# A change to a kernel

A Trainium2 kernel in raw Bass. Each change is traced through the code before it is run; then its result is given, and at the end why.

## The inputs

From the reference program:

~~~python
kernel_name = 'mk_seq_postln_d1_jaxref_r4_69a562'
_drawn_inputs = setup_inputs
def setup_inputs(seed: int=0):
    np.random.seed(seed)
    _w = jnp.asarray
    def _L0_attn_setup():
        import jax, jax.numpy as jnp
        import numpy as np
        B, L, D = (2, 512, 256)
        H, HD = (16, 64)
        LD = 64
        key = jax.random.key(seed)
        ks = jax.random.split(key, 6)
        s = lambda fan_in: 1.0 / np.sqrt(fan_in)
        x_bld = jax.random.normal(ks[0], (B, L, D), dtype=jnp.float32)
        Wq = jax.random.normal(ks[1], (D, H, HD), dtype=jnp.float32) * s(D)
        Wkv_down = jax.random.normal(ks[2], (D, LD), dtype=jnp.float32) * s(D)
        Wk_up = jax.random.normal(ks[3], (LD, H, HD), dtype=jnp.float32) * s(LD)
        Wv_up = jax.random.normal(ks[4], (LD, H, HD), dtype=jnp.float32) * s(LD)
        Wout = jax.random.normal(ks[5], (H, HD, D), dtype=jnp.float32) * s(H * HD)
        return {'x_bld': x_bld, 'Wq': Wq, 'Wkv_down': Wkv_down, 'Wk_up': Wk_up, 'Wv_up': Wv_up, 'Wout': Wout}
    _L0_attn_in = _L0_attn_setup()
    def _L0_ffn_setup():
        import math
        import jax, jax.numpy as jnp
        import numpy as np
        CAPACITY_FACTOR = 1.25
        key = jax.random.key(seed)
        ks = jax.random.split(key, 5)
        B, S, H, F, E = (4, 1024, 256, 256, 32)
        scale_in = 1.0 / math.sqrt(H)
        scale_mid = 1.0 / math.sqrt(F)
        return {'x': jax.random.normal(ks[0], (B, S, H), dtype=jnp.float32), 'w_router': jax.random.normal(ks[1], (H, E), dtype=jnp.float32) * scale_in, 'w_gate': jax.random.normal(ks[2], (E, H, F), dtype=jnp.float32) * scale_in, 'w_up': jax.random.normal(ks[3], (E, H, F), dtype=jnp.float32) * scale_in, 'w_down': jax.random.normal(ks[4], (E, F, H), dtype=jnp.float32) * scale_mid}
    _L0_ffn_in = _L0_ffn_setup()
    _d = {'L0_attn_x_bld': _L0_attn_in['x_bld'], 'L0_attn_Wq': _L0_attn_in['Wq'], 'L0_attn_Wkv_down': _L0_attn_in['Wkv_down'], 'L0_attn_Wk_up': _L0_attn_in['Wk_up'], 'L0_attn_Wv_up': _L0_attn_in['Wv_up'], 'L0_attn_Wout': _L0_attn_in['Wout'], 'L0_ffn_w_router': _L0_ffn_in['w_router'], 'L0_ffn_w_gate': _L0_ffn_in['w_gate'], 'L0_ffn_w_up': _L0_ffn_in['w_up'], 'L0_ffn_w_down': _L0_ffn_in['w_down']}
    _x0 = _d['L0_attn_x_bld']
    _d['L0_attn_x_bld'] = jax.random.normal(jax.random.fold_in(jax.random.key(seed), 1), (8, 1024, 256), dtype=_x0.dtype)
    del _x0
    return _d
def setup_inputs(seed=0):
    import zlib
    import numpy as np
    out = dict(_drawn_inputs(seed))
    spreads = {}
    factors = {}
    for name, (base, spread) in spreads.items():
        noise = np.random.default_rng([zlib.crc32(name.encode()), seed]).standard_normal(out[name].shape)
        drawn = base * np.exp(spread * noise) if base else spread * noise
        out[name] = jnp.asarray(drawn.astype(out[name].dtype))
    for name, factor in factors.items():
        out[name] = (out[name] * factor).astype(out[name].dtype)
    return out
~~~

## The kernel

This version passes the check below. Parts that the changes do not touch are left out, as marked.

~~~python
import math
from contextlib import ExitStack
import numpy as np
import concourse.bass as bass
from concourse import mybir
ALU = mybir.AluOpType
ACT = mybir.ActivationFunctionType
AX = mybir.AxisListType
F32 = mybir.dt.float32
F32R = mybir.dt.float32r
BF16 = mybir.dt.bfloat16
I32 = mybir.dt.int32
P = 128
BANK = 512
EPS = 1e-5
MASKED = -1e30
FAR = 2.0 ** 22
def build_layer(nc, x, Wq, Wkv, Wk_up, Wv_up, Wout, w_router, w_gate, w_up, w_down, out):
    B, L, D = x.shape
    _, H, HD = Wq.shape
    LD = Wkv.shape[1]
    E, _, F = w_gate.shape
    T = B * L
    C = int(math.ceil(1.25 * T / E))
    NT = L // P
    NPAIR = H // 2
    KD = D // P
    KF = F // P
    HPB = BANK // P
    assert HD == 64 and LD == 64 and KD == 2 and KF == 2 and NT == 8 and D == 256 and C <= BANK
    SLOTS = E * C
    W = D + 2
    GATE, TOKEN = D, D + 1
    BLOCKS = [(r, min(P, C - r)) for r in range(0, C, P)]
    NB = len(BLOCKS)
    AHEAD = 8
    assert E % AHEAD == 0
    PAIRS = B * NPAIR
    NSLOT = 12
    SLOT = [(0, j) for j in range(HPB)] + [(1, j) for j in range(NT)]
    first_query = lambda t: P * max(0, SLOT[t][1] - HPB * SLOT[t][0])
    on_diagonal = lambda t: SLOT[t][1] >= HPB * SLOT[t][0]
    UNITS = ([(h, i, 0) for i in range(HPB) for h in range(2)]
             + [(h, i, k) for i in range(HPB, NT) for k in range(2) for h in range(2)])
    NU = len(UNITS)
    UNITS_AT = [range(2 * t, 2 * t + 2) for t in range(NSLOT)]
    assert NU == 2 * NSLOT
    kept_by = lambda n: n // NSLOT * NT + sum(on_diagonal(t) for t in range(n % NSLOT + 1))
    NPROBS = 6
    NHEADS = NPAIR + 1
    NADD = 11
    ADDS_OF = [2, 2, 3, 4, 5, 5, 6, 7, 8, 9, 10, 11]
    slots_x = nc.dram_tensor("slots_x", [SLOTS, W], F32, kind="Internal").ap()
# ... lines 54 to 56 left out
    with ExitStack() as ctx:
        def sb(name, shape, dt=F32, stack=ctx):
            return stack.enter_context(nc.sbuf_tensor(name, shape, dt))
        def sem(name):
            return ctx.enter_context(nc.semaphore(name))
        turned_ps = [ctx.enter_context(nc.psum_tensor(f"turned_ps{i}", [P, 2, BANK], F32)) for i in range(2)]
        row_ps = [ctx.enter_context(nc.psum_tensor(f"row_ps{i}", [P, BANK], F32)) for i in range(2)]
        value_ps = ctx.enter_context(nc.psum_tensor("value_ps", [P, BANK], F32))
        misc_ps = ctx.enter_context(nc.psum_tensor("misc_ps", [P, BANK], F32))
        ident = sb("ident", [P, P])
        stat6 = sb("stat6", [P, 16, 6])
# ... lines 68 to 71 left out
        attn = ExitStack()
# ... lines 73 to 76 left out
        ones_f = sb("ones_f", [P, LD], F32, attn)
# ... lines 78 to 87 left out
        fold_v = sb("fold_v", [P, NPAIR, D], F32, attn)
        q_hl = [sb(f"q_hl{i}", [P, 2, L], F32R, attn) for i in range(2)]
        q_max = sb("q_max", [LD + 1, 2, 2, BANK], F32R, attn)
        probs = sb("probs", [P, NPROBS, 2, BANK], F32, attn)
        sums = [sb(f"sums{c}", [P, 2, BANK], F32, attn) for c in range(2)]
        unit_max = sb("unit_max", [P, NT, 2], F32, attn)
        neg_max = [sb(f"neg_max{c}", [P, NT], F32, attn) for c in range(2)]
        max_rows = [sb(f"max_rows{c}", [NT, P], F32R, attn) for c in range(2)]
        sums_cols = sb("sums_cols", [P, BANK], F32, attn)
        rinv = sb("rinv", [P, BANK // 32], F32, attn)
        rinv_rows = [sb(f"rinv_rows{c}", [P, BANK], F32, attn) for c in range(2)]
        headsT = sb("headsT", [P, NHEADS, L], F32, attn)
        x1 = sb("x1", [P, NT, W], F32, attn)
        x1T = sb("x1T", [P, KD, L], F32, attn)
        lat_full = x1T[0:LD, 0, :]
        token_i = sb("token_i", [P, NT], I32, attn)
        token_f = sb("token_f", [P, NT], F32, attn)
        alone = sb("alone", [P, 3, NT], F32, attn)
        wkv2 = sb("wkv2", [P, KD, 2 * LD], F32, attn)
# ... lines 107 to 118 left out
        at = [0]
        def carve(cols):
            at[0] += cols
            return room[:, at[0] - cols:at[0]]
# ... lines 123 to 129 left out
        ZR = 2
# ... lines 131 to 147 left out
        misc_full = sem("misc_full")
# ... lines 149 to 164 left out
        added = sem("added")
        kept = sem("kept")
        inverse_done = sem("inverse_done")
        inverse_rows = sem("inverse_rows")
        normalised = sem("normalised")
# ... lines 170 to 193 left out
        ex_sent = [sem(f"ex_sent{i}") for i in range(4)]
        FIRST_USES = ([("wqT", c) for c in range(4)] + [("wkT", 0), ("wvT", 0)]
                      + [("A", h, kd) for h in range(2) for kd in range(KD)]
                      + [("V", h, c) for h in range(2) for c in range(4)]
                      + [("xT", 0, c) for c in (0, 2, 1, 3)] + [("lat", 0, hf) for hf in range(2)]
                      + [("q", 0, 0), ("q", 0, 1), ("q", 1, 0), ("keys", 0)])
        FIRST = {u: i for i, u in enumerate(FIRST_USES)}
        first_bank = lambda n: turned_ps[n // 2 % 2][:, n % 2, :]
        EARLY, LATE = {}, {}
        for gp in range(PAIRS):
            b, p = divmod(gp, NPAIR)
            late = {t: [] for t in range(NSLOT)}
            late[0].append(("maxT", gp, 1))
            if gp + 1 < PAIRS:
                late[1].append(("q", gp + 1, 1))
                EARLY[gp, 4] = [("maxT", gp + 1, 0)]
            if gp:
                late[4].append(("sums", gp - 1, 1))
            late[6].append(("sums", gp, 0))
            if gp + 2 < PAIRS:
                late[9 if p == NPAIR - 2 else 8].append(("q", gp + 2, 0))
            if b and p == 0:
                for i, t in enumerate((3, 5, 7, 10, 11)):
                    late[t].append(("proj", b - 1, i))
            if b and p == 1:
                for i, t in enumerate((3, 5, 7)):
                    late[t].append(("proj", b - 1, 5 + i))
                for kd in range(KD):
                    late[10 + kd].append(("x1T", b - 1, 0, kd))
            if b and p == 2:
                for kd in range(KD):
                    late[3 + 2 * kd].append(("x1T", b - 1, 1, kd))
                late[7].append(("logits", b - 1))
            if b and p == 3:
                late[3].append(("pos", b - 1))
            if b + 1 < B and p == NPAIR - 2:
                for t, c in zip((3, 5, 7, 8), (0, 2, 1, 3)):
                    late[t].append(("xT", b + 1, c))
                late[10].append(("lat", b + 1, 0))
                late[11].append(("lat", b + 1, 1))
            if b + 1 < B and p == NPAIR - 1:
                late[5].append(("keys", b + 1))
            for t in range(NSLOT):
                LATE[gp, t] = late[t]
        LAST = B - 1
        ENDING = ([("sums", PAIRS - 1, 1)] + [("proj", LAST, i) for i in range(NT)]
                  + [("x1T", LAST, hf, kd) for hf in range(2) for kd in range(KD)] + [("logits", LAST), ("pos", LAST)])
        MISC_USES = [("maxT", 0, 0)]
        for gp in range(PAIRS):
            for t in range(NSLOT):
                MISC_USES += EARLY.get((gp, t), []) + LATE[gp, t]
        MISC_USES += ENDING
        MISC = {u: i for i, u in enumerate(MISC_USES)}
        assert len(MISC) == len(MISC_USES)
        def wait_full(eng, use):
            if use in FIRST:
                eng.wait_ge(first_full, FIRST[use] + 1)
                return first_bank(FIRST[use])
            eng.wait_ge(misc_full, MISC[use] + 1)
            return misc_ps[:, :]
        def free_of(use):
            return first_free[FIRST[use] % 4] if use in FIRST else misc_free
        def wait_emptied(eng, use):
            if use in FIRST:
                eng.wait_ge(first_free[FIRST[use] % 4], FIRST[use] // 4 + 1)
            else:
                eng.wait_ge(misc_free, MISC[use] + 1)
        def y_use(e, n):
            return (e * NB + n) % 2, (e * NB + n) // 2
        ex_ring = [row_ps[0], row_ps[1], value_ps, misc_ps]
        NCONST = 17
        block = ctx.enter_context(nc.Block())
        @block.sync
        def _(sp):
# ... lines 268 to 280 left out
            def load_q_max(gp, c):
                cols = slice(c * BANK, (c + 1) * BANK)
                sp.wait_ge(q_hi_done, 2 * gp + c + 1)
                for h in range(2):
                    sp.dma_start(q_max[0:LD, c, h, :].bitcast(F32), q_hl[gp % 2][h * LD:(h + 1) * LD, h, cols].bitcast(F32)
                                 ).then_inc(q_max_loaded[c], 16)
                wait_emptied(sp, ("maxT", gp, c))
                sp.dma_start(q_max[LD:LD + 1, c, :, :].rearrange("p h q -> p (h q)").bitcast(F32),
                             max_rows[c][:, :].bitcast(F32)).then_inc(q_max_loaded[c], 16)
# ... lines 290 to 304 left out
            sp.wait_ge(alone_ready, B)
            sp.dma_start(out_tiles[LAST], x_in[LAST % 2][:, :, :]).then_inc(alone_stored, 16)
            sp.wait_ge(sent, 16 * NT * B)
            sp.wait_ge(routed, B)
            sp.wait_ge(misc_free, len(MISC))
            sp.wait_ge(gate_exp, B)
            sp.wait_ge(alone_stored, 16 * B)
            def load_expert(e):
                k = e % AHEAD
                for m, w in enumerate((w_gate, w_up, w_down)):
                    sp.dma_start(ex_w[k][:, m], w[e].rearrange("(k p) f -> p k f", p=P)).then_inc(ex_loaded[k], 16)
                for n, (r0, nr) in enumerate(BLOCKS):
                    sp.dma_start(ex_x[0:nr, k, n, :], slots_x[e * C + r0:e * C + r0 + nr, :]).then_inc(ex_loaded[k], 16)
# ... lines 318 to 324 left out
        def _(pool):
# ... lines 326 to 331 left out
            nc.gpsimd.memset(future[:, :], 0.0).then_inc(const_ready, 1)
            nc.gpsimd.memset(ones_f[:, :], 1.0).then_inc(const_ready, 1)
            nc.gpsimd.memset(before_bf[:, :], 1.0).then_inc(const_ready, 1)
            nc.gpsimd.memset(ones_bf[:, :], 1.0).then_inc(const_ready, 1)
            nc.gpsimd.memset(minus_half[:, :], -0.5).then_inc(const_ready, 1)
            nc.gpsimd.iota(expert_i[:, :], [[1, E]], base=-E, channel_multiplier=0).then_inc(const_ready, 1)
            pool.wait_ge(const_ready, 12)
            nc.gpsimd.affine_select(out=ident[:, :], in_=ident[:, :], pattern=[[-1, P]], compare_op=ALU.not_equal,
                                    fill=1.0, base=0, channel_multiplier=1).then_inc(const_ready, 1)
# ... lines 341 to 346 left out
            nc.gpsimd.tensor_copy(token_f[:, :], token_i[:, :]).then_inc(const_ready, 1)
            pool.wait_ge(w_loaded, 16 * 7)
            nc.gpsimd.tensor_copy(wkv_hi[:, :, :], wkv2[:, :, :]).then_inc(wkv_split, 1)
            pool.wait_ge(wkv_split, 1)
            nc.gpsimd.tensor_tensor(wkv_lo[:, :, :], wkv2[:, :, :], wkv_hi[:, :, :].bitcast(F32), ALU.subtract
                                    ).then_inc(wkv_split, 1)
            pool.wait_ge(zeroed, 16 * (SLOTS // (ZR * P)))
            def keep_past(gp, t):
                n = gp * NSLOT + t
                q0 = first_query(t)
                block = probs[:, n % NPROBS, :, q0:q0 + P]
                pool.wait_ge(exp_done, n + 1)
                nc.gpsimd.affine_select(out=block, in_=block, pattern=[[0, 2], [1, P]], compare_op=ALU.is_ge, fill=0.0,
                                        base=0, channel_multiplier=-1).then_inc(kept, 1)
            def add_probs(gp, t):
                c, j = SLOT[t]
                n = gp * NSLOT + t
                now = probs[:, n % NPROBS]
                q0 = first_query(t)
                pool.wait_ge(exp_done, n + 1)
                if on_diagonal(t):
                    pool.wait_ge(kept, kept_by(n))
                if c == 0 and j == 0:
                    if gp:
                        pool.wait_ge(misc_full, MISC["sums", gp - 1, 0] + 1)
                    nc.gpsimd.tensor_copy(sums[0][:, :, 0:P], now[:, :, 0:P]).then_inc(added, 1)
                elif j == 1:
                    if c == 1 and gp:
                        pool.wait_ge(misc_full, MISC["sums", gp - 1, 1] + 1)
                    before = probs[:, (n - 1) % NPROBS]
                    nc.gpsimd.tensor_tensor(sums[c][:, :, q0:BANK], before[:, :, q0:BANK], now[:, :, q0:BANK], ALU.add
                                            ).then_inc(added, 1)
                elif j > 1:
                    pool.wait_ge(added, gp * NADD + ADDS_OF[t] - 1)
                    nc.gpsimd.tensor_tensor(sums[c][:, :, q0:BANK], sums[c][:, :, q0:BANK], now[:, :, q0:BANK], ALU.add
                                            ).then_inc(added, 1)
            def divide(gp, c):
                dst = headsT[:, gp % NHEADS, c * BANK:(c + 1) * BANK]
                pool.wait_ge(value_free, 2 * gp + c + 1)
                pool.wait_ge(inverse_rows, 2 * gp + c + 1)
                nc.gpsimd.tensor_tensor(dst, dst, rinv_rows[c][:, :], ALU.mult).then_inc(normalised, 1)
            def roots(b, hf):
                tiles = slice(hf * HPB, (hf + 1) * HPB)
                pool.wait_ge(var_ready, b * 2 + hf + 1)
                nc.gpsimd.tensor_tensor(rstd[:, tiles], var_eps[:, tiles], minus_half[:, tiles], ALU.pow
                                        ).then_inc(rstd_ready, 1)
                pool.wait_ge(rstd_ready, b * 2 + hf + 1)
                nc.gpsimd.tensor_tensor(alone[:, 0, tiles], rstd[:, tiles], rstd[:, tiles], ALU.mult
                                        ).then_inc(alone_step, 1)
                pool.wait_ge(alone_step, b * 6 + hf * 3 + 1)
                nc.gpsimd.tensor_tensor(alone[:, 0, tiles], alone[:, 0, tiles], mean_var[:, tiles, 1], ALU.mult
                                        ).then_inc(alone_step, 1)
                pool.wait_ge(alone_step, b * 6 + hf * 3 + 2)
                nc.gpsimd.tensor_scalar(alone[:, 1, tiles], alone[:, 0, tiles], EPS / 4, None, ALU.add
                                        ).then_inc(alone_step, 1)
                pool.wait_ge(alone_step, b * 6 + hf * 3 + 3)
                nc.gpsimd.tensor_tensor(alone[:, 2, tiles], alone[:, 1, tiles], minus_half[:, tiles], ALU.pow
                                        ).then_inc(alone_scale, 1)
            def send(b, i):
                pool.wait_ge(send_ready, b + 1)
                nc.gpsimd.indirect_dma_start(
                    out=slots_x, out_offset=bass.IndirectOffsetOnAxis(ap=send_idx[:, i:i + 1], axis=0),
                    in_=x1[:, i, :], in_offset=None, bounds_check=SLOTS - 1, oob_is_err=False).then_inc(sent, 16)
            for gp in range(PAIRS):
                b, p = divmod(gp, NPAIR)
                for t in range(NSLOT):
                    if on_diagonal(t):
                        keep_past(gp, t)
                    if gp + t:
                        add_probs(*divmod(gp * NSLOT + t - 1, NSLOT))
                    if gp and t == 0:
                        divide(gp - 1, 0)
                    if gp and t == 6:
                        divide(gp - 1, 1)
                    if b and (p, t) in ((1, 0), (2, 0)):
                        roots(b - 1, p - 1)
                    if b and p in (4, 5) and t < HPB:
                        send(b - 1, (p - 4) * HPB + t)
            add_probs(PAIRS - 1, NSLOT - 1)
            for c in range(2):
                divide(PAIRS - 1, c)
            for hf in range(2):
                roots(LAST, hf)
            for i in range(NT):
                send(LAST, i)
            pool.wait_ge(sent, 16 * NT * B)
            pool.wait_ge(alone_stored, 16 * B)
            def root(e):
                part = slice(e % 4 * NB, (e % 4 + 1) * NB)
                pool.wait_ge(var_ready, 2 * B + e + 1)
                nc.gpsimd.tensor_tensor(rstd[:, part], var_eps[:, part], minus_half[:, part], ALU.pow
                                        ).then_inc(rstd_ready, 1)
                pool.wait_ge(rstd_ready, 2 * B + e + 1)
                nc.gpsimd.tensor_tensor(shift[:, part], neg_mean[:, part], rstd[:, part], ALU.mult
                                        ).then_inc(shift_ready, 1)
            def send_back(e):
                pool.wait_ge(ex_o_ready, e + 1)
                for n, (r0, nr) in enumerate(BLOCKS):
                    nc.gpsimd.indirect_dma_start(
                        out=out_rows, out_offset=bass.IndirectOffsetOnAxis(
                            ap=ex_x[0:nr, e % AHEAD, n, TOKEN:W].bitcast(I32), axis=0),
                        in_=ex_y[0:nr, e % 4, n, :], in_offset=None, bounds_check=T - 1, oob_is_err=False
                        ).then_inc(ex_sent[e % 4], 16)
# ... lines 450 to 457 left out
        def _(pe):
            def take(use):
                if use in FIRST:
                    n = FIRST[use]
                    if n >= 4:
                        pe.wait_ge(first_free[n % 4], n // 4)
                    return first_bank(n)
                if MISC[use]:
                    pe.wait_ge(misc_free, MISC[use])
                return misc_ps[:, :]
            def full_of(use):
                return first_full if use in FIRST else misc_full
# ... lines 470 to 503 left out
            def product(bank, w_hi, w_lo, hf):
                passes = [(w, x, kd) for w, x in ((w_hi, xT_hi), (w_lo, xT_hi), (w_hi, xT_lo)) for kd in range(KD)]
                for n, (w, x, kd) in enumerate(passes):
                    mm = nc.tensor.matmul(bank, w[:, kd, :], x[:, kd, hf * BANK:(hf + 1) * BANK],
                                          start=(n == 0), stop=(n == len(passes) - 1))
                return mm
            def turn_x(b, c):
                use = ("xT", b, c)
                bank = take(use)
                kd, t0 = c // 2, HPB * (c % 2)
                pe.wait_ge(x_loaded[b % 2], 16 * (b // 2 + 1))
                for k in range(HPB):
                    mm = nc.tensor.transpose(bank[:, k * P:(k + 1) * P], x_in[b % 2][:, t0 + k, kd * P:(kd + 1) * P],
                                             ident[:, :])
                mm.then_inc(full_of(use), 1)
            def make_latents(b, hf):
                use = ("lat", b, hf)
                wait_emptied(pe, ("xT", b, hf))
                wait_emptied(pe, ("xT", b, 2 + hf))
                bank = take(use)
                product(bank, wkv_hi, wkv_lo, hf).then_inc(full_of(use), 1)
            def turn_latents(b):
                use = ("keys", b)
                bank = take(use)
                pe.wait_ge(lat_full_done, 2 * (b + 1))
                for j in range(NT):
                    mm = nc.tensor.transpose(bank[:, j * LD:(j + 1) * LD], lat_full[:, j * P:(j + 1) * P], ident[0:LD, 0:LD])
                mm.then_inc(full_of(use), 1)
            def project_q(gp, hf):
                use = ("q", gp, hf)
                b, p = divmod(gp, NPAIR)
                if p == 0:
                    wait_emptied(pe, ("xT", b, hf))
                    wait_emptied(pe, ("xT", b, 2 + hf))
                bank = take(use)
                w = slice(p * P, (p + 1) * P)
                product(bank, fold_hi[:, :, w], fold_lo[:, :, w], hf).then_inc(full_of(use), 1)
            def row_scores(gp, u):
# ... lines 542 to 552 left out
                nc.tensor.matmul(dst[:, 0:k1 - k0], q_hl[gp % 2][:, h, i * P:(i + 1) * P], lat_hi[b % 2][:, k0:k1],
                                 start=True, stop=True).then_inc(rows_full, 1)
            def turn_max(gp, c):
                use = ("maxT", gp, c)
                bank = take(use)
                if c == 0:
                    pe.wait_ge(max_done, gp * NU + 2 * HPB)
                else:
                    pe.wait_ge(max_combined, gp + 1)
                nc.tensor.transpose(bank[0:NT, 0:P], neg_max[c][:, :], ident[:, :]).then_inc(misc_full, 1)
            def turned_scores(gp, t):
                n = gp * NSLOT + t
# ... lines 565 to 578 left out
            def values(n0):
                for n in (n0, n0 + 1):
# ... lines 581 to 583 left out
                    if j == 0:
                        if 2 * gp + c:
                            pe.wait_ge(value_free, 2 * gp + c)
                        if gp % NPAIR == 0 and c == 0:
                            wait_emptied(pe, ("keys", b))
                    if n == n0:
                        pe.wait_ge(exp_done, n0 + 2)
                    if on_diagonal(t):
                        pe.wait_ge(kept, kept_by(n))
                    q0 = first_query(t)
                    for h in range(2):
                        mm = nc.tensor.matmul(value_ps[h * LD:(h + 1) * LD, q0:BANK], lat_keys[b % 2][:, j, :],
                                              probs[:, n % NPROBS, h, q0:BANK], start=(j == 0),
                                              stop=(j == HPB * (c + 1) - 1))
                mm.then_inc(values_done, 1)
            def total(gp, c):
                use = ("sums", gp, c)
                bank = take(use)
                pe.wait_ge(added, gp * NADD + (HPB if c == 0 else NADD))
                for h in range(2):
                    mm = nc.tensor.matmul(bank[h * LD:(h + 1) * LD, :], ones_f[:, :], sums[c][:, h, :], start=True, stop=True)
                mm.then_inc(full_of(use), 1)
            def project_out(b, i):
                bank = take(("proj", b, i))
                if i % HPB == 0:
                    pe.wait_ge(normalised, 2 * (NPAIR * (b + 1) - 1) + i // HPB + 1)
                for j in range(NPAIR):
                    mm = nc.tensor.matmul(bank[:, 0:D], headsT[:, (NPAIR * b + j) % NHEADS, i * P:(i + 1) * P], fold_v[:, j, :],
                                          start=(j == 0), stop=(j == NPAIR - 1))
                mm.then_inc(misc_full, 1)
            def turn_x1(b, hf, kd):
                use = ("x1T", b, hf, kd)
                bank = take(use)
                pe.wait_ge(x1_ready, b * 2 + hf + 1)
                for k in range(HPB):
                    mm = nc.tensor.transpose(bank[:, k * P:(k + 1) * P], x1[:, hf * HPB + k, kd * P:(kd + 1) * P], ident[:, :])
                mm.then_inc(full_of(use), 1)
            def route(b):
                use = ("logits", b)
                bank = take(use)
                for i in range(NT):
                    for kd in range(KD):
                        mm = nc.tensor.matmul(bank[:, i * E:(i + 1) * E], x1T[:, kd, i * P:(i + 1) * P],
                                              wr[:, kd, :], start=(kd == 0), stop=(kd == KD - 1))
                mm.then_inc(full_of(use), 1)
            def count(b):
                use = ("pos", b)
                bank = take(use)
                pe.wait_ge(onehot_ready, b + 1)
                nc.tensor.matmul(bank[:, 0:NT * E], before_bf[:, :], onehot[:, :, :].rearrange("p t e -> p (t e)"),
                                 start=True, stop=False)
                for d in range(1, NT):
                    nc.tensor.matmul(bank[:, d * E:NT * E], ones_bf[:, :],
                                     onehot[:, 0:NT - d, :].rearrange("p t e -> p (t e)"), start=False, stop=False)
                nc.tensor.matmul(bank[:, 0:NT * E], ones_bf[:, :], earlier[:, :, :].rearrange("p t e -> p (t e)"),
                                 start=False, stop=True).then_inc(full_of(use), 1)
            STAGES = {"xT": turn_x, "lat": make_latents, "keys": turn_latents, "q": project_q, "maxT": turn_max,
                      "sums": total, "proj": project_out, "x1T": turn_x1, "logits": route, "pos": count}
# ... lines 642 to 667 left out
            for use in ENDING:
                if use[0] == "logits":
                    for kd in range(KD):
                        wait_emptied(pe, ("x1T", LAST, 1, kd))
                STAGES[use[0]](*use[1:])
            pe.wait_ge(routed, B)
            pe.wait_ge(misc_free, len(MISC))
            def transpose_rows(e):
                k = e % AHEAD
                pe.wait_ge(ex_loaded[k], (e // AHEAD + 1) * (16 * (3 + NB)))
                if e:
                    pe.wait_ge(ex_t_ready, e)
                for kd in range(KD):
                    for n, (r0, nr) in enumerate(BLOCKS):
                        mm = nc.tensor.transpose(ex_ring[kd][:, r0:r0 + nr], ex_x[0:nr, k, n, kd * P:(kd + 1) * P],
                                                 ident[0:nr, 0:nr])
                mm.then_inc(ex_t_full, 1)
            def gate_and_up(e):
                pe.wait_ge(ex_t_ready, e + 1)
                for f in range(KF):
                    if e:
                        pe.wait_ge(ex_h_ready[f], e)
                    for m in range(2):
                        for kd in range(KD):
                            mm = nc.tensor.matmul(turned_ps[f][:, m, 0:C],
                                                  ex_w[e % AHEAD][:, m, kd, f * P:(f + 1) * P], ex_xT[:, e % 4, kd, :],
                                                  start=(kd == 0), stop=(kd == KD - 1))
                    mm.then_inc(ex_g_full, 1)
            def down(e):
                for f in range(KF):
                    pe.wait_ge(ex_h_ready[f], e + 1)
                for n, (r0, nr) in enumerate(BLOCKS):
                    bank, uses = y_use(e, n)
                    if uses:
                        pe.wait_ge(ex_y_free[bank], uses)
                    for f in range(KF):
                        mm = nc.tensor.matmul(ex_ring[2 + bank][0:nr, 0:D], ex_h[:, e % 4, f, r0:r0 + nr],
                                              ex_w[e % AHEAD][:, 2, f, :], start=(f == 0), stop=(f == KF - 1))
                    mm.then_inc(ex_y_full, 1)
# ... lines 707 to 716 left out
        def _(act):
            for name, dst in (("wkT", wkT), ("wvT", wvT)):
                use = (name, 0)
                bank = wait_full(act, use)
                nc.scalar.copy(dst, bank).then_inc(free_of(use), 1)
            for h in range(2):
                for kd in range(KD):
# ... lines 724 to 734 left out
            def high_x(b, c):
                bank = wait_full(act, ("xT", b, c))
                nc.scalar.copy(xT_hi[:, c // 2, (c % 2) * BANK:(c % 2 + 1) * BANK], bank).then_inc(xT_hi_done, 1)
            def high_latents(b, hf):
                cols = slice(hf * BANK, (hf + 1) * BANK)
                bank = wait_full(act, ("lat", b, hf))
                nc.scalar.copy(lat_hi[b % 2][:, cols], bank).then_inc(lat_hi_done, 1)
                nc.scalar.copy(lat_full[:, cols], bank[0:LD, :]).then_inc(lat_full_done, 1)
            def high_q(gp, hf):
                cols = slice(hf * BANK, (hf + 1) * BANK)
                bank = wait_full(act, ("q", gp, hf))
                nc.scalar.copy(q_hl[gp % 2][0:LD, 0, cols], bank[0:LD, :])
                nc.scalar.copy(q_hl[gp % 2][LD:, 1, cols], bank[LD:, :]).then_inc(q_hi_done, 1)
            def copy_x1T(b, hf, kd):
                use = ("x1T", b, hf, kd)
                bank = wait_full(act, use)
                nc.scalar.copy(x1T[:, kd, hf * BANK:(hf + 1) * BANK], bank).then_inc(free_of(use), 1)
            STAGES = {"xT": high_x, "lat": high_latents, "q": high_q, "x1T": copy_x1T}
            def exponentials(gp, t):
                n = gp * NSLOT + t
                q0 = first_query(t)
                act.wait_ge(turned_full, n + 1)
                if n >= NPROBS:
                    before = n - NPROBS
                    act.wait_ge(values_done, before // 2 + 1)
                    act.wait_ge(added, before // NSLOT * NADD + ADDS_OF[before % NSLOT])
                nc.scalar.activation(probs[:, n % NPROBS, :, q0:BANK], turned_ps[n % 2][:, :, q0:BANK], ACT.Exp
                                     ).then_inc(exp_done, 1)
            def copy_heads(gp, c):
                if gp >= NHEADS and gp % NPAIR == 1:
                    act.wait_ge(misc_full, MISC["proj", gp // NPAIR - 1, HPB * (c + 1) - 1] + 1)
                last = gp * NSLOT + (HPB - 1 if c == 0 else NSLOT - 1)
                act.wait_ge(values_done, last // 2 + 1)
                nc.scalar.copy(headsT[:, gp % NHEADS, c * BANK:(c + 1) * BANK], value_ps[:, :]).then_inc(value_free, 1)
            def pass_alone(b, i):
                act.wait_ge(x1_ready, b * 2 + i // HPB + 1)
                act.wait_ge(alone_scale, b * 2 + i // HPB + 1)
                ins = nc.scalar.activation(x_in[b % 2][:, i, :], x1[:, i, 0:D], ACT.Identity, scale=alone[:, 2, i:i + 1])
                if i == NT - 1:
                    ins.then_inc(alone_ready, 1)
            def gate_exponentials(b):
                act.wait_ge(logit_ready, b + 1)
                nc.scalar.activation(work_b[:, :, :], work_a[:, :, :], ACT.Exp).then_inc(gate_exp, 1)
# ... lines 778 to 806 left out
            def activate(e):
                for f in range(KF):
                    act.wait_ge(ex_g_full, e * KF + f + 1)
                    nc.scalar.activation(ex_s[:, e % 4, f, :], turned_ps[f][:, 0, 0:C], ACT.Silu).then_inc(ex_s_ready, 1)
            def normalise_out(e):
                act.wait_ge(shift_ready, e + 1)
                for n, (r0, nr) in enumerate(BLOCKS):
                    k = e % 4 * NB + n
                    last = nc.scalar.activation(ex_y[0:nr, e % 4, n, :], ex_y[0:nr, e % 4, n, :], ACT.Identity,
                                                bias=shift[0:nr, k:k + 1], scale=rstd[0:nr, k:k + 1])
                last.then_inc(ex_o_ready, 1)
# ... lines 818 to 826 left out
        def _(dve):
            steps = [0]
            def step(ins):
                steps[0] += 1
                ins.then_inc(dve_step, 1)
            def settle():
                dve.wait_ge(dve_step, steps[0])
# ... lines 834 to 848 left out
            def low_x(b, c):
                use = ("xT", b, c)
                dve.wait_ge(xT_hi_done, 4 * b + (0, 2, 1, 3).index(c) + 1)
                bank = wait_full(dve, use)
                cols = slice((c % 2) * BANK, (c % 2 + 1) * BANK)
                nc.vector.tensor_tensor(xT_lo[:, c // 2, cols], bank, xT_hi[:, c // 2, cols].bitcast(F32),
                                        ALU.subtract).then_inc(free_of(use), 1)
            def low_latents(b, hf):
                use = ("lat", b, hf)
                dve.wait_ge(lat_hi_done, 2 * b + hf + 1)
                dve.wait_ge(lat_full_done, 2 * b + hf + 1)
                bank = wait_full(dve, use)
                cols = slice(hf * BANK, (hf + 1) * BANK)
                nc.vector.tensor_tensor(lat_lo[b % 2][0:LD, cols], bank[0:LD, :], lat_hi[b % 2][0:LD, cols].bitcast(F32),
                                        ALU.subtract).then_inc(free_of(use), 1)
            def copy_keys(b):
                use = ("keys", b)
                bank = wait_full(dve, use)
                nc.vector.tensor_copy(lat_keys[b % 2][:, :, :].rearrange("p j c -> p (j c)"), bank).then_inc(free_of(use), 1)
            def low_q(gp, hf):
                use = ("q", gp, hf)
                dve.wait_ge(q_hi_done, 2 * gp + hf + 1)
                bank = wait_full(dve, use)
                cols = slice(hf * BANK, (hf + 1) * BANK)
                q = q_hl[gp % 2]
                nc.vector.tensor_tensor(q[LD:, 0, cols], bank[0:LD, :], q[0:LD, 0, cols].bitcast(F32), ALU.subtract)
                nc.vector.tensor_tensor(q[0:LD, 1, cols], bank[LD:, :], q[LD:, 1, cols].bitcast(F32), ALU.subtract
                                        ).then_inc(free_of(use), 1)
            def row_max(gp, u):
# ... lines 878 to 882 left out
                if u in (0, 2 * HPB) and gp:
                    dve.wait_ge(misc_full, MISC["maxT", gp - 1, c] + 1)
                dst = neg_max[0][:, at:at + 1] if c == 0 else unit_max[:, at, k:k + 1]
                dve.wait_ge(rows_full, n + 1)
                if k * BANK + width == (i + 1) * P:
                    nc.vector.tensor_tensor_reduce(masked_row[n % 2][:, 0:width], row_ps[n % 2][:, 0:width], future[:, BANK - width:],
                                                   scale=-1.0, scalar=-MASKED, op0=ALU.add, op1=ALU.min, accum_out=dst
                                                   ).then_inc(max_done, 1)
                else:
                    nc.vector.tensor_reduce(dst, row_ps[n % 2][:, 0:width], AX.X, ALU.max, negate=True
                                            ).then_inc(max_done, 1)
                if u == NU - 1:
                    dve.wait_ge(max_done, n + 1)
                    nc.vector.tensor_reduce(neg_max[1][:, :], unit_max[:, :, :], AX.X, ALU.min).then_inc(max_combined, 1)
            def copy_max(gp, c):
                use = ("maxT", gp, c)
                if gp:
                    dve.wait_ge(q_max_loaded[c], 48 * gp)
                bank = wait_full(dve, use)
                nc.vector.tensor_copy(max_rows[c][:, :], bank[0:NT, 0:P]).then_inc(misc_free, 1)
            def invert(gp, c):
                use = ("sums", gp, c)
                bank = wait_full(dve, use)
                nc.vector.transpose(sums_cols[:, :], bank).then_inc(free_of(use), 1)
            def invert_rows(gp, c):
                use = ("sums", gp, c)
                n = 2 * gp + c
                wait_emptied(dve, use)
                nc.vector.reciprocal(rinv[:, :], sums_cols[:, :].rearrange("p (n q) -> p n q", q=32)[:, :, 0]
                                     ).then_inc(inverse_done, 1)
                dve.wait_ge(inverse_done, n + 1)
                if gp:
                    dve.wait_ge(normalised, n - 1)
                nc.vector.transpose(rinv_rows[c][:, :], rinv[:, :].unsqueeze(2).to_broadcast([P, BANK // 32, 32])
                                    ).then_inc(inverse_rows, 1)
            def statistics(b, i):
                wait_emptied(dve, ("proj", b, i))
                step(nc.vector.bn_stats(stat6[:, i, :], x1[:, i, 0:D]))
            def add_x(b, i):
                use = ("proj", b, i)
                if b and i == 0:
                    dve.wait_ge(sent, 16 * NT * b)
                dve.wait_ge(x_loaded[b % 2], 16 * (b // 2 + 1))
                bank = wait_full(dve, use)
                nc.vector.tensor_tensor(x1[:, i, 0:D], bank[:, 0:D], x_in[b % 2][:, i, :], ALU.add).then_inc(free_of(use), 1)
                if i % HPB:
                    statistics(b, i - 1)
                if i % HPB == HPB - 1:
                    statistics(b, i)
            def variance(b, hf):
                tiles = slice(hf * HPB, (hf + 1) * HPB)
                settle()
                for i in range(hf * HPB, (hf + 1) * HPB):
                    last = nc.vector.bn_aggr(mean_var[:, i, :], stat6[:, i, :])
                step(last)
                settle()
                nc.vector.tensor_scalar(var_eps[:, tiles], mean_var[:, tiles, 1], EPS, None, ALU.add).then_inc(var_ready, 1)
            def normalise(b, hf):
                dve.wait_ge(rstd_ready, b * 2 + hf + 1)
                for i in range(hf * HPB, (hf + 1) * HPB):
                    last = nc.vector.tensor_scalar(x1[:, i, 0:D], x1[:, i, 0:D], mean_var[:, i, 0:1], rstd[:, i:i + 1],
                                                   ALU.subtract, ALU.mult)
                last.then_inc(x1_ready, 1)
# ... lines 946 to 988 left out
            STAGES = {"xT": low_x, "lat": low_latents, "keys": copy_keys, "q": low_q, "maxT": copy_max, "sums": invert,
# ... lines 990 to 1000 left out
            for gp in range(PAIRS):
                b, p = divmod(gp, NPAIR)
                for t in range(NSLOT):
                    for use in EARLY.get((gp, t), []):
                        STAGES[use[0]](*use[1:])
                    if gp + 1 < PAIRS:
                        for u in UNITS_AT[t]:
                            row_max(gp + 1, u)
                    if gp + t:
                        for use in LATE[divmod(gp * NSLOT + t - 1, NSLOT)]:
                            if use[0] == "q":
                                low_q(*use[1:])
                            if use[0] == "sums":
                                invert_rows(*use[1:])
                    for use in LATE[gp, t]:
                        if use[0] in STAGES and use[0] != "q":
                            STAGES[use[0]](*use[1:])
                    if b and (p, t) in ((0, 11), (1, 8)):
                        variance(b - 1, p)
                    if b and (p, t) in ((1, 3), (2, 2)):
                        normalise(b - 1, p - 1)
            for use in ENDING:
                if use[0] in STAGES:
                    STAGES[use[0]](*use[1:])
                if use[0] == "sums":
                    invert_rows(*use[1:])
                if use[0] == "proj" and use[2] in (HPB - 1, NT - 1):
                    variance(LAST, use[2] // HPB)
                if use[0] == "proj" and use[2] in (HPB, NT - 1):
                    normalise(LAST, use[2] // (NT - 1))
            def copy_rows(e):
                dve.wait_ge(ex_t_full, e + 1)
                nc.vector.tensor_copy(ex_xT[:, e % 4, 0, :], ex_ring[0][:, 0:C])
                nc.vector.tensor_copy(ex_xT[:, e % 4, 1, :], ex_ring[1][:, 0:C]).then_inc(ex_t_ready, 1)
            def hidden(e):
                for f in range(KF):
                    dve.wait_ge(ex_s_ready, e * KF + f + 1)
                    nc.vector.tensor_tensor(ex_h[:, e % 4, f, :], ex_s[:, e % 4, f, :], turned_ps[f][:, 1, 0:C],
                                            ALU.mult).then_inc(ex_h_ready[f], 1)
# ... lines 1040 to 1072 left out
_INS = ["L0_attn_x_bld", "L0_attn_Wq", "L0_attn_Wkv_down", "L0_attn_Wk_up", "L0_attn_Wv_up", "L0_attn_Wout",
        "L0_ffn_w_router", "L0_ffn_w_gate", "L0_ffn_w_up", "L0_ffn_w_down"]
_OUT = "layer_out"
def kernel(**inputs):
# ... lines 1077 to 1080 left out
    for name in _INS:
        a = np.ascontiguousarray(inputs[name])
        arrays["in_" + name] = a
        aps.append(nc.dram_tensor("in_" + name, a.shape, mybir.dt.from_np(a.dtype), kind="ExternalInput").ap())
    aps.append(nc.dram_tensor(_OUT, inputs["L0_attn_x_bld"].shape, F32, kind="ExternalOutput").ap())
# ... lines 1086 to 1089 left out
~~~

## The check

Each version is built for the chip and then run in the instruction-level simulator with its race detector on. The run must end, and the outputs must be finite and agree with the reference within bounds. A version can fail by a data race, a semaphore race, a deadlock, NaN or inf, wrong values, a read of memory that it has not written, or a refusal by the build. The simulator fills memory that was never written with NaN and refuses most reads of bytes that still belong to an earlier tile.

## Change 1, to the kernel above

~~~diff
--- before.py
+++ after.py
@@ -94,7 +94,7 @@
         neg_max = [sb(f"neg_max{c}", [P, NT], F32, attn) for c in range(2)]
         max_rows = [sb(f"max_rows{c}", [NT, P], F32R, attn) for c in range(2)]
         sums_cols = sb("sums_cols", [P, BANK], F32, attn)
-        rinv = sb("rinv", [P, BANK // 32], F32, attn)
+        rinv = sb("rinv", [P, 2, BANK // 32], F32, attn)
         rinv_rows = [sb(f"rinv_rows{c}", [P, BANK], F32, attn) for c in range(2)]
         headsT = sb("headsT", [P, NHEADS, L], F32, attn)
         x1 = sb("x1", [P, NT, W], F32, attn)
@@ -200,6 +200,7 @@
         FIRST = {u: i for i, u in enumerate(FIRST_USES)}
         first_bank = lambda n: turned_ps[n // 2 % 2][:, n % 2, :]
         EARLY, LATE = {}, {}
+        last_sums = ("sums", PAIRS - 1)
         for gp in range(PAIRS):
             b, p = divmod(gp, NPAIR)
             late = {t: [] for t in range(NSLOT)}
@@ -208,16 +209,15 @@
                 late[1].append(("q", gp + 1, 1))
                 EARLY[gp, 4] = [("maxT", gp + 1, 0)]
             if gp:
-                late[4].append(("sums", gp - 1, 1))
-            late[6].append(("sums", gp, 0))
+                late[2].append(("sums", gp - 1))
             if gp + 2 < PAIRS:
                 late[9 if p == NPAIR - 2 else 8].append(("q", gp + 2, 0))
             if b and p == 0:
-                for i, t in enumerate((3, 5, 7, 10, 11)):
+                for i, t in enumerate((7, 9, 10, 11)):
                     late[t].append(("proj", b - 1, i))
             if b and p == 1:
-                for i, t in enumerate((3, 5, 7)):
-                    late[t].append(("proj", b - 1, 5 + i))
+                for i, t in enumerate((3, 5, 7, 9)):
+                    late[t].append(("proj", b - 1, HPB + i))
                 for kd in range(KD):
                     late[10 + kd].append(("x1T", b - 1, 0, kd))
             if b and p == 2:
@@ -236,7 +236,7 @@
             for t in range(NSLOT):
                 LATE[gp, t] = late[t]
         LAST = B - 1
-        ENDING = ([("sums", PAIRS - 1, 1)] + [("proj", LAST, i) for i in range(NT)]
+        ENDING = ([last_sums] + [("proj", LAST, i) for i in range(NT)]
                   + [("x1T", LAST, hf, kd) for hf in range(2) for kd in range(KD)] + [("logits", LAST), ("pos", LAST)])
         MISC_USES = [("maxT", 0, 0)]
         for gp in range(PAIRS):
@@ -368,11 +368,9 @@
                     pool.wait_ge(kept, kept_by(n))
                 if c == 0 and j == 0:
                     if gp:
-                        pool.wait_ge(misc_full, MISC["sums", gp - 1, 0] + 1)
+                        pool.wait_ge(misc_full, MISC["sums", gp - 1] + 1)
                     nc.gpsimd.tensor_copy(sums[0][:, :, 0:P], now[:, :, 0:P]).then_inc(added, 1)
                 elif j == 1:
-                    if c == 1 and gp:
-                        pool.wait_ge(misc_full, MISC["sums", gp - 1, 1] + 1)
                     before = probs[:, (n - 1) % NPROBS]
                     nc.gpsimd.tensor_tensor(sums[c][:, :, q0:BANK], before[:, :, q0:BANK], now[:, :, q0:BANK], ALU.add
                                             ).then_inc(added, 1)
@@ -414,10 +412,8 @@
                         keep_past(gp, t)
                     if gp + t:
                         add_probs(*divmod(gp * NSLOT + t - 1, NSLOT))
-                    if gp and t == 0:
-                        divide(gp - 1, 0)
-                    if gp and t == 6:
-                        divide(gp - 1, 1)
+                    if gp and t in (5, 7):
+                        divide(gp - 1, t // 7)
                     if b and (p, t) in ((1, 0), (2, 0)):
                         roots(b - 1, p - 1)
                     if b and p in (4, 5) and t < HPB:
@@ -596,12 +592,15 @@
                                               probs[:, n % NPROBS, h, q0:BANK], start=(j == 0),
                                               stop=(j == HPB * (c + 1) - 1))
                 mm.then_inc(values_done, 1)
-            def total(gp, c):
-                use = ("sums", gp, c)
+            def total(gp):
+                use = ("sums", gp)
                 bank = take(use)
-                pe.wait_ge(added, gp * NADD + (HPB if c == 0 else NADD))
+                pe.wait_ge(added, (gp + 1) * NADD)
                 for h in range(2):
-                    mm = nc.tensor.matmul(bank[h * LD:(h + 1) * LD, :], ones_f[:, :], sums[c][:, h, :], start=True, stop=True)
+                    for c in range(2):
+                        k = 2 * h + c
+                        mm = nc.tensor.matmul(bank[k * 32:(k + 1) * 32, :], ones_f[:, 0:32], sums[c][:, h, :],
+                                              start=True, stop=True)
                 mm.then_inc(full_of(use), 1)
             def project_out(b, i):
                 bank = take(("proj", b, i))
@@ -900,21 +899,26 @@
                     dve.wait_ge(q_max_loaded[c], 48 * gp)
                 bank = wait_full(dve, use)
                 nc.vector.tensor_copy(max_rows[c][:, :], bank[0:NT, 0:P]).then_inc(misc_free, 1)
-            def invert(gp, c):
-                use = ("sums", gp, c)
+            def invert(gp):
+                use = ("sums", gp)
                 bank = wait_full(dve, use)
                 nc.vector.transpose(sums_cols[:, :], bank).then_inc(free_of(use), 1)
-            def invert_rows(gp, c):
-                use = ("sums", gp, c)
-                n = 2 * gp + c
-                wait_emptied(dve, use)
-                nc.vector.reciprocal(rinv[:, :], sums_cols[:, :].rearrange("p (n q) -> p n q", q=32)[:, :, 0]
-                                     ).then_inc(inverse_done, 1)
-                dve.wait_ge(inverse_done, n + 1)
-                if gp:
-                    dve.wait_ge(normalised, n - 1)
-                nc.vector.transpose(rinv_rows[c][:, :], rinv[:, :].unsqueeze(2).to_broadcast([P, BANK // 32, 32])
-                                    ).then_inc(inverse_rows, 1)
+            def invert_rows(gp):
+                wait_emptied(dve, ("sums", gp))
+                cols = sums_cols[:, :].rearrange("p (n q) -> p n q", q=32)[:, :, 0]
+                for c in range(2):
+                    nc.vector.reciprocal(rinv[:, c, :], cols).then_inc(inverse_done, 1)
+                dve.wait_ge(inverse_done, 6 * gp + 2)
+                for c in range(2):
+                    for h in range(2):
+                        src, dst = (64 * h + 32 * k for k in (c, 1 - c))
+                        nc.vector.tensor_copy(rinv[dst:dst + 32, c, :], rinv[src:src + 32, c, :]).then_inc(inverse_done, 1)
+                for c in range(2):
+                    dve.wait_ge(inverse_done, 6 * gp + 4 + 2 * c)
+                    if gp:
+                        dve.wait_ge(normalised, 2 * gp + c - 1)
+                    nc.vector.transpose(rinv_rows[c][:, :], rinv[:, c, :].unsqueeze(2).to_broadcast([P, BANK // 32, 32])
+                                        ).then_inc(inverse_rows, 1)
             def statistics(b, i):
                 wait_emptied(dve, ("proj", b, i))
                 step(nc.vector.bn_stats(stat6[:, i, :], x1[:, i, 0:D]))
~~~

### Trace

1. The hunks, in order.
- `rinv` grows from [P, 16] to [P, 2, 16], 64 bytes more per partition.
- `last_sums = ("sums", PAIRS - 1)` is new.
- Schedule: `("sums", gp-1, 1)` in late[4] and `("sums", gp, 0)` in late[6] become one `("sums", gp - 1)` in late[2]. proj 0..3 move to p == 0, t = 7, 9, 10, 11, and proj 4..7 to p == 1, t = 3, 5, 7, 9.
- `ENDING` starts with `last_sums`.
- Pool `add_probs`: one wait on `MISC["sums", gp - 1]` at c == 0, j == 0; the wait at c == 1, j == 1 is removed.
- Pool `divide` moves from t = 0, 6 to t = 5, 7.
- PE `total(gp)`: four matmuls into 32-partition strips of `misc_ps`.
- DVE `invert`, `invert_rows`: one transpose, two reciprocals, four cross-partition copies, two transposes; `inverse_done` counts 6 per gp.

2. Constants. `PAIRS` = 8*8 = 64. `SLOT` is (0,0..3), (1,0..7), so `NSLOT` = 12. `ADDS_OF` gives 11 adds per gp: t=0 copy 1, t=1 add 2, t=2 3, t=3 4, t=4 (c=1, j=0) none yet listed 5. Checking the indexing: `ADDS_OF` = [2,2,3,4,5,5,6,...,11], so index 0 is 2, because probs of t=0 is also read at t=1; index 4 is 5 for the same reason, and index 11 is 11. The adds are 4 + 7 = 11. Consistent.

3. Does `total` get its sums? `pe.wait_ge(added, (gp + 1) * NADD)` needs all 11 adds of gp, the last from `add_probs(gp, 11)`, issued on Pool at iteration gp+1, t=0, after `keep_past(gp+1, 0)`. The next Pool instruction is `add_probs(gp+1, 0)` at t=1, which waits `misc_full >= MISC["sums", gp] + 1`. The PE issues `("sums", gp)` in LATE[gp+1, 2]. So Pool blocks at t=1 of gp+1, having done `keep_past(gp+1, 0)` and `keep_past(gp+1, 1)` first (t=1: on_diagonal(1) holds, so `keep_past` comes before `add_probs`).

4. Does PE reach LATE[gp+1, 2] with Pool so blocked? The PE loop is in the part left out. Before that stage it may issue turned_scores for t up to about 3 and values of (0,1). `values(n0)` waits `exp_done` n0+2 and `kept` for t=0, 1; both kept entries are issued before Pool blocks. The kept of t=2 comes after `add_probs(gp+1, 1)`, so a values(2) placed before the stage would need Pool past the block. Values take pairs, so values(2,3) would need exp of t=3 and would normally come at t >= 3; the order is not shown. The old schedule: `add_probs(gp, 0)` waited on `("sums", gp-1, 0)`, done in LATE[gp-1, 6]. The old c == 1, j == 1 wait was on LATE[gp, 4], with Pool's add at t=5 issued in iteration 6; keep_past there ran to t=6. That shows PE at LATE[gp, 4] required no kept beyond t=6. The new one has a margin of keep_past t=1 against stage 2.

5. The exponentials. ACT at n >= 6 waits `added` and `values_done` of n-6. Exp of (gp+1, t) uses before = (gp, t+6). For t=5: before is (gp, 11), `ADDS_OF[11]` = 11, satisfied by add_probs(gp, 11). For t=0..5 no add of gp+1 is needed. So no `added` wait holds ACT up to t=5 while Pool is blocked; it still waits `values_done`, the last for pair (gp, 10/11). Then turned_scores up to t=2, the slot of that stage, are not held by Pool. The ring of two `turned_ps` needs only exp. PE's waits for turned_scores t=3 or 4 hold.

6. Misc bank order. `MISC_USES` order at gp: LATE 0 maxT(gp,1), LATE 1 q(gp+1,1), LATE 2 sums(gp-1), EARLY 4 maxT(gp+1,0), then the others. `take` waits `misc_free >= MISC[use]`, so uses are emptied in order. Is the emptying order the same? q's release is by `low_q`, which DVE issues at iteration t+1 for LATE t: low_q(gp+1,1) at iteration 2, and in the same iteration `invert(gp-1)` follows in the LATE[gp,2] loop. At iteration 3 `invert_rows(gp-1)` runs. Order kept: maxT at 0, q at 2, sums at 2. No inversion.

7. Does DVE block on something that Pool must do? In iteration 3, `invert_rows(gp-1)` waits `normalised >= 2*(gp-1)+c-1` for its own argument g = gp-1, g > 0. For g, c=0: 2g-1, that is divide(g-1, 0) done; count after divide(g-1,0) is 2(g-1)+1 = 2g-1. c=1: 2g, divide(g-1,1). Those run in Pool at iteration gp-1 = g, t = 5, 7. So they are issued one gp earlier than iteration g+1. No cycle.

8. Divide placing. `divide(gp-1, 0)` at Pool t=5 waits `inverse_rows >= 2*(gp-1)+1`, produced at DVE iteration 3 of gp. Pool meanwhile has issued keep and add through t=4. DVE at iterations 0..3 does row_max(gp+1, u) for u up to 7, which depend on rows from PE. PE issues row_scores(gp+1) using q(gp+1). Nothing of that needs Pool beyond early adds, in the printed lines. DVE maxT(gp,1) waits `q_max_loaded[1]` for gp-1's loads. No divide dependence.
Pool's t=5 divide waiting delays keep(6). Late[3] for b, p==1 has proj, handled next.

9. proj. `project_out(b-1, 0)` at PE LATE[(b,0), 7] waits `normalised >= 2*(8b-1)+1`: divide(8b-1, 0), at Pool iteration t=5 of gp = 8b. It needs inverse_rows from DVE iteration 3. Good: Pool at t=5 precedes. PE at stage 7 has issued earlier scores; Pool to t=5 needs exp of t=5 (keep_past(gp,5)) and add(4). Supplied. proj 4 at p=1, t=3 waits 2*(8b-1)+2: divide(8b-1, 1) at Pool t=7 of p=0. Long before. Here tile 4 has HPB offset: `HPB + i`, i=0..3 gives 4..7. Tiles 0..3 fall in p=0. All eight are present, so `MISC["proj", ., 3]` and 7 exist.

10. Variance at DVE (0,11) for hf=0: needs statistics(b,3), issued by `add_x(b,3)` in LATE t=11, before the variance line in the same iteration. Good. Variance hf=1 at (1,8): needs add_x of 7, which is now at p=1, t=9. Variance(b-1,1) at t=8 runs first.

11. Consequence: was it also so before? Formerly proj 5..7 sat at t=3,5,7 and 4 at (0,11), so 7 was done before t=8. Now `variance(b-1, 1)` in iteration 8 calls `settle()`, waiting for dve_step issued so far. statistics(b,6) is issued by add_x(b,7), and statistics(b,7) as well (`i % HPB == HPB - 1`), both at t=9. So `bn_aggr(mean_var[:, i, :], stat6[:, i, :])` for i=6 and 7 reads `stat6[:, 6]` and `stat6[:, 7]` before they are written for this batch. Does the diff alter `if b and (p, t) in ((0, 11), (1, 8))`? No hunk touches it.

12. What is in `stat6[:, 6:8]` at b=1, gp=9, t=8? `stat6` is [P, 16, 6]. Its writers in the printed lines are `statistics` only up to then; the expert phase, which likely reuses slots, is later. Add_x(0, 4), (0,5), (0,6) ran at t=3, 5, 7, giving statistics 4 (from add_x 5) and 5 (from add_x 6). Statistics 6 and 7 have never run, so the bytes have never been written, unless left-out code clears stat6. The first meeting is at batch 0's variance in gp=9, a read of unwritten SBUF.

13. How it shows. If the simulator refuses the read or reports NaN, the outcome differs. Memory never written holds NaN; if the read passes, the bn_aggr result goes to mean_var[:, 6:8], then var_eps, then Pool's `roots` at (2, 0): pow of NaN, alone scales NaN, normalise gives NaN x1 rows, and NaN outputs. A race is also present: the later bn_stats write at t=9 follows the bn_aggr read on the same DVE queue, with `settle()` after `step(last)` between them, so that write is ordered behind the read. The read itself is not unordered either. The NaN or uninitialised read is met first in execution.

14. Remaining places, briefly. `total`: outputs at partitions 0, 32, 64, 96, M = 32, each starting its own quadrant, so the `start=True` clears do not overlap; contents k = 2h+c. `invert` transposes 32x32 blocks, so sums_cols[p, 32n] holds query 32n+(p%32). The copies: for c=0, h=0: src 0, dst 32; c=1: src 32, dst 0; right. `inverse_done` 6g+4 and 6g+6 match the copy order. The first `normalised` wait at g=1 is 1. `alone` starts unaffected. `ones_f[:, 0:32]` lies inside LD=64. The WAR of `rinv` by the next reciprocal is ordered by `wait_emptied(dve, ("sums", gp))`, which waits for `invert`'s transpose, a later DVE instruction than the earlier transposes.

15. Weighing. The stale variance is certain on every schedule, because DVE issues in program order and `variance(b - 1, p)` at (1, 8) precedes `add_x(b - 1, 7)` at (1, 9). For batch 0 the two stat6 columns are unwritten, which points to NaN reads from bn_aggr. The question between E and G turns on the report: a never-written region in a directly allocated buffer is filled with NaN, so the NaN appears on the way, and no stale tile is involved. The forecast is failure through NaN, with an unwritten-read report next likely.

Verdict before the run: it produces NaN or inf (chance of passing: 4 in 100).

### Result

The version read memory that it had not written, or went out of bounds.

~~~text
RuntimeError: Attempt to read data for sbuf tensor stat6 (id: 7) accessed memory that's uninitialized
~~~

## Trying a fix

Steps 10 to 12 of the trace already found this fault: `variance(b - 1, 1)` stays at `(1, 8)` while `proj` 7, and with it `statistics` 6 and 7, moved to t = 9. The tensor `stat6` named in the message holds columns 6 and 7 never written for batch 0.

~~~diff
--- before.py
+++ after.py
@@ -1020,5 +1020,5 @@
                         if use[0] in STAGES and use[0] != "q":
                             STAGES[use[0]](*use[1:])
-                    if b and (p, t) in ((0, 11), (1, 8)):
+                    if b and (p, t) in ((0, 11), (1, 9)):
                         variance(b - 1, p)
                     if b and (p, t) in ((1, 3), (2, 2)):
~~~

At `(1, 9)` the LATE loop runs `add_x(b - 1, 7)` and both missing `statistics` calls before `variance`, and `settle()` then waits for them. `roots` at `(2, 0)` and `normalise` at `(2, 2)` still come later. No count or space changes. The new strip sums and partition copies look right on paper, but their values have not yet been compared, and the left-out scheduling lines leave some risk. Chance of passing: 88 in 100.

The patched version passed the check.

The pass confirms the order at `(1, 9)`, and its comparison covers the strip sums and partition copies that the forecast left open; the patched version was not run on a chip. The patch cures the fault and keeps the whole change. It gives up one slot between `variance(b - 1, 1)` and `roots` at `(2, 0)`. The printed lines show no other literal slot to mend.

## Why change 1 failed

Each `stat6` column must be written earlier in the DVE's program than the `bn_aggr` that reads it. The rule comes from the code and the message: `settle()` counts only steps already issued, so it cannot wait for later ones. In the original kernel proj 7 stood at t = 7, one slot before the variance, and that protected the line. A chip would be harmed (not run): batch 0 would aggregate leftover bytes, batches 1 to 6 the previous batch's statistics.

The trace in hindsight. The cause was reached, in steps 10 to 12, with step 11 deciding. The way of failing was not: step 15, "The forecast is failure through NaN", is false, since the simulator refused the uninitialised read itself.

Step 4, "keep_past there ran to t=6", is false: `on_diagonal` holds only for t = 0 to 3 and 8 to 11, so the last was t = 3. Also in step 4, "The kept of t=2 comes after `add_probs(gp+1, 1)`" is false: at t = 2 the Pool loop issues `keep_past` before that add, so it comes only after `add_probs(gp+1, 0)`. Step 3, "The next Pool instruction is `add_probs(gp+1, 0)`", skips `keep_past(gp+1, 1)`, which its own last sentence puts first. Step 6 puts all the other uses after EARLY 4, which is false for pairs that have uses in LATE 3, such as proj 4. Step 8, "delays keep(6)": the next is t = 8. Step 9, "(keep_past(gp,5))": no such call is made. Step 13, "A race is also present", is false: both instructions are on the DVE, with a `settle()` between, as its next words show.

Steps 4 and 5 rested on the left-out PE loop. The message settles step 12's doubt about left-out code clearing `stat6`.

To carry over. When a change moves producers to later slots of a hand-made schedule, compare the last producer's new slot with every consumer fixed by a literal slot number, especially where the consumer's wait counts only steps already issued.
